# A change to a kernel

A Trainium2 kernel in raw Bass. Each change is traced through the code before it is run; then its result is given, and at the end why.

## The inputs

From the reference program:

~~~python
kernel_name = 'mk_rec_standalone_d1_rec_r8_9eeb9f'
~~~

The reference program's inputs, by name, type and shape:

~~~text
r_dx: float32 [512, 13]
r_sx: int32 [512, 26]
L0_rec_emb_table: float32 [26, 12500, 64]
L0_rec_att_w_W: float32 [64, 64]
L0_rec_att_w_b: float32 [64]
L0_rec_att_d_W: float32 [64, 1]
L0_rec_att_d_b: float32 [1]
L0_rec_bn_gamma: float32 [77]
L0_rec_bn_beta: float32 [77]
L0_rec_w1: float32 [77, 256]
L0_rec_b1: float32 [256]
L0_rec_w2: float32 [256, 128]
L0_rec_b2: float32 [128]
L0_rec_w3: float32 [128, 64]
L0_rec_b3: float32 [64]
L0_rec_wf: float32 [64, 1]
L0_rec_bf: float32 [1]
~~~

## The kernel

This version passes the check below. Parts that the changes do not touch are left out, as marked.

~~~python
import concourse.bass as bass
from concourse import mybir
from contextlib import ExitStack
F32 = mybir.dt.float32
I32 = mybir.dt.int32
ALU = mybir.AluOpType
ACT = mybir.ActivationFunctionType
AX = mybir.AxisListType
B, F, V, D, A, ND = 512, 26, 12500, 64, 64, 13
# ... lines 10 to 35 stand in the diff
        def sb(name, shape, dt=F32):
            return ctx.enter_context(nc.sbuf_tensor(name, shape, dt))
        def ps(name, shape):
            return ctx.enter_context(nc.psum_tensor(name, shape, F32))
        def sem(name):
            return ctx.enter_context(nc.semaphore(name))
        ident = sb("ident", [128, 128])
        att_w2 = sb("att_w2", [128, A])
        att_bias = sb("att_bias", [128, 1])
        att_d_slide = sb("att_d_slide", [128, 2 * (K - 1) + Q])
        score_bias = sb("score_bias", [128, 1])
        w1_sb = sb("w1_sb", [FEA, H1])
        w2_sb = sb("w2_sb", [128, H1 // 128, H2])
        w3_sb = sb("w3_sb", [H2, H3])
        wf_sb = sb("wf_sb", [H3, 1])
        b1_sb = sb("b1_sb", [128, H1 // 128])
        b2_sb = sb("b2_sb", [H2, 1])
        b3_sb = sb("b3_sb", [H3, 1])
        bf_sb = sb("bf_sb", [1, 1])
# ... lines 55 to 69 stand in the diff
        neg_max = sb("neg_max", [128, 2])
        expd = sb("expd", [128, NPAIR])
# ... lines 72 to 82 stand in the diff
        h1 = sb("h1", [128, H1 // 128, B])
        h2 = sb("h2", [H2, B])
        h3 = sb("h3", [H3, B])
        prob = sb("prob", [1, B])
        z_ps = ps("z_ps", [128, 4, 512])
        s_ps = ps("s_ps", [128, 512])
        g_ps = ps("g_ps", [128, 512])
        tr_ps = [ps(f"tr_ps{i}", [128, 512]) for i in range(2)]
        l2_ps, l3_ps = (g_ps, tr_ps[0]), (tr_ps[1], s_ps)
        sx_loaded = sem("sx_loaded")
        consts_made = sem("consts_made")
        zeros_made = sem("zeros_made")
        att_loaded = sem("att_loaded")
        dense_loaded = sem("dense_loaded")
# ... lines 97 to 103 stand in the diff
        z_ready = sem("z_ready")
        hid_ready = sem("hid_ready")
        scored = sem("scored")
        max_step = sem("max_step")
        exp_done = sem("exp_done")
        inv_done = sem("inv_done")
        skew_done = sem("skew_done")
# ... lines 111 to 117 stand in the diff
        dx_turned = sem("dx_turned")
        dx_ready = sem("dx_ready")
        feat_ready = sem("feat_ready")
        stats_done = sem("stats_done")
# ... lines 122 to 124 left out
        feat_n_ready = [sem(f"feat_n_ready{h}") for h in range(H)]
        l1_done = [sem(f"l1_done{h}") for h in range(H)]
        h1_ready = [[sem(f"h1_ready{h}{m}") for m in range(H1 // 128)] for h in range(H)]
        l2_done = [sem(f"l2_done{h}") for h in range(H)]
        h2_ready = [sem(f"h2_ready{h}") for h in range(H)]
        l3_done = [sem(f"l3_done{h}") for h in range(H)]
        h3_ready = [sem(f"h3_ready{h}") for h in range(H)]
# ... lines 132 to 168 stand in the diff
                sp.dma_start(att_bias[p:p + D, :], att_wb.rearrange("(a n) -> a n", n=1)).then_inc(att_loaded, 16)
            sp.wait_ge(zeros_made, 1)
            for h in range(H):
                p = h * D
                sp.dma_start(att_d_slide[p:p + D, 2 * (K - 1) + h:2 * (K - 1) + h + 1],
                             att_d).then_inc(att_loaded, 16)
            sp.dma_start(score_bias[:, :], att_db.partition_broadcast(128)).then_inc(att_loaded, 16)
            sp.dma_start(w1_sb[:, :], w1).then_inc(dense_loaded, 16)
            sp.dma_start(w2_sb[:, :, :], w2.rearrange("(m p) n -> p m n", p=128)).then_inc(dense_loaded, 16)
            sp.dma_start(w3_sb[:, :], w3).then_inc(dense_loaded, 16)
            sp.dma_start(wf_sb[:, :], wf).then_inc(dense_loaded, 16)
            for m in range(H1 // 128):
                sp.dma_start(b1_sb[:, m:m + 1],
                             b1[m * 128:(m + 1) * 128].rearrange("(p n) -> p n", n=1)).then_inc(dense_loaded, 16)
            sp.dma_start(b2_sb[:, :], b2.rearrange("(p n) -> p n", n=1)).then_inc(dense_loaded, 16)
            sp.dma_start(b3_sb[:, :], b3.rearrange("(p n) -> p n", n=1)).then_inc(dense_loaded, 16)
            sp.dma_start(bf_sb[:, :], bf.rearrange("(p n) -> p n", n=1)).then_inc(dense_loaded, 16)
# ... lines 186 to 236 stand in the diff
                    pe.wait_ge(prod_ready, (u + 1) * 2)
                if n >= 2:
                    pe.wait_ge(hid_ready, n - 1)
                cols = prod[:, u % PROD_RING, :, :].rearrange("p (k c) n -> p k (c n)", k=2)
                for h in range(H):
                    rows = slice(h * D, (h + 1) * D)
                    for kk in range(2):
# ... lines 244 to 277 stand in the diff
                        m = 4 * (n // 2 - lo) + 2 * h + n % 2
                        mm = nc.tensor.matmul(g_bank(q)[D * h:D * (h + 1), j * C * F:(j + 1) * C * F],
                                              emb[:, n, h, :],
# ... lines 281 to 328 stand in the diff
                for m in range(H1 // 128):
                    nc.tensor.matmul(z_ps[:, 2 * h + m, 0:BH], w1_sb[:, m * 128:(m + 1) * 128],
                                     feat_n[:, h * BH:(h + 1) * BH], start=True, stop=True).then_inc(l1_done[h], 1)
            for h in range(H):
                for m in range(H1 // 128):
                    pe.wait_ge(h1_ready[h][m], 1)
                    mm = nc.tensor.matmul(l2_ps[h][:, 0:BH], w2_sb[:, m, :], h1[:, m, h * BH:(h + 1) * BH],
                                          start=(m == 0), stop=(m == H1 // 128 - 1))
                mm.then_inc(l2_done[h], 1)
            for h in range(H):
                pe.wait_ge(h2_ready[h], 1)
                nc.tensor.matmul(l3_ps[h][0:H3, 0:BH], w3_sb[:, :], h2[:, h * BH:(h + 1) * BH],
                                 start=True, stop=True).then_inc(l3_done[h], 1)
            for h in range(H):
                pe.wait_ge(h3_ready[h], 1)
                nc.tensor.matmul(z_ps[0:1, h, 0:BH], wf_sb[:, :], h3[:, h * BH:(h + 1) * BH],
                                 start=True, stop=True).then_inc(logit_done[h], 1)
        @block.scalar
        def _(act):
            def spread(v):
# ... lines 349 to 356 stand in the diff
                    act.wait_ge(scored, u - (HID_RING - 1))
                act.wait_ge(z_ready, n + 1)
                nc.scalar.activation(hid[:, u % HID_RING, :, lo:lo + width],
                                     z_ps[:, 2 * (n % 2):2 * (n % 2) + 2, 0:width], ACT.Relu,
                                     bias=att_bias[:, :], scale=1.0).then_inc(hid_ready, 1)
            def exponentials(b):
                act.wait_ge(max_step, (b + 1) * 2)
                if b > 0:
# ... lines 365 to 390 stand in the diff
            def relu_bias(dst, src, bias, ready):
                nc.scalar.activation(dst, src, ACT.Relu, bias=bias, scale=1.0).then_inc(ready, 1)
            for h in range(H):
                act.wait_ge(l1_done[h], 1)
                relu_bias(h1[:, 0, h * BH:(h + 1) * BH], z_ps[:, 2 * h, 0:BH], b1_sb[:, 0:1], h1_ready[h][0])
            act.wait_ge(l2_done[1], 1)
            relu_bias(h2[:, BH:B], l2_ps[1][:, 0:BH], b2_sb[:, :], h2_ready[1])
            act.wait_ge(l3_done[1], 1)
# ... lines 399 to 428 stand in the diff
                if v >= PROD_RING:
                    dve.wait_ge(z_ready, (v - PROD_RING + 1) * NR)
                t = tr_ps[v % 2][:, :]
                left = bass.AP(t.tensor, t.offset, [list(t.ap)[0], [Q, X], [0, NDELTA], [1, F]])
                e = emb_t[:, v, :, :]
                right = bass.AP(e.tensor, e.offset + 1, [list(e.ap)[0], [FW, X], [1, NDELTA], [1, F]])
                slot = prod[:, v % PROD_RING, :, :]
                nc.vector.tensor_tensor(slot[:, :, 0:NFULL].rearrange("p x (s i) -> p x s i", i=F), left, right,
                                        ALU.mult).then_inc(prod_ready, 1)
                nc.vector.tensor_tensor(slot[:, :, NFULL:NPAIR],
                                        t[:, 0:X * Q].rearrange("p (x j) -> p x j", j=Q)[:, :, 0:F // 2],
                                        e[:, :, F // 2:F], ALU.mult).then_inc(prod_ready, 1)
            def maxima(b):
                dve.wait_ge(scored, BLOCKS[b][1])
                nc.vector.tensor_reduce(neg_max[:, 0:1], s_ps[:, 0:NPAIR], AX.X, ALU.max, negate=True).then_inc(max_step, 1)
                dve.wait_ge(max_step, b * 2 + 1)
                nc.vector.scalar_tensor_tensor(out=neg_max[:, 1:2], in0=neg_max[:, 0:1], scalar=score_bias[:, :],
                                               in1=score_bias[:, :], op0=ALU.subtract, op1=ALU.add).then_inc(max_step, 1)
            def weights(b):
                dve.wait_ge(exp_done, b + 1)
                nc.vector.reciprocal(denom[:, 1:2], denom[:, 0:1]).then_inc(inv_done, 1)
                dve.wait_ge(inv_done, b + 1)
                if b > 0:
                    dve.wait_ge(compact_ready, b)
                base = att_skew[:, :, :]
                part = list(base.ap)[0]
                full = bass.AP(base.tensor, base.offset + 1, [part, [1, NDELTA], [FW + 1, F]])
                half = bass.AP(base.tensor, base.offset + F // 2, [part, [FW + 1, F // 2]])
                nc.vector.tensor_scalar(full, expd[:, 0:NFULL].rearrange("p (s i) -> p s i", i=F),
# ... lines 458 to 467 stand in the diff
            def pooling(q):
# ... lines 469 to 486 stand in the diff
                dve.wait_ge(feat_ready, (t + 1) * H)
                for h in range(H):
# ... lines 489 to 526 stand in the diff
            nc.vector.reciprocal(bn_tmp[:, 1:2], bn_tmp[:, 0:1]).then_inc(bn_step, 1)
            dve.wait_ge(bn_step, 2)
            nc.vector.tensor_tensor(bn_tmp[:, 2:3], bn_tmp[:, 1:2], gamma_sb[:, :], ALU.mult).then_inc(bn_step, 1)
            nc.vector.tensor_scalar(bn_tmp[:, 3:4], bn_mv[:, 0:1], -1.0, None, ALU.mult).then_inc(neg_mean, 1)
            dve.wait_ge(neg_mean, 1)
            dve.wait_ge(bn_step, 3)
            nc.vector.scalar_tensor_tensor(out=bn_tmp[:, 4:5], in0=bn_tmp[:, 2:3], scalar=bn_tmp[:, 3:4],
                                           in1=beta_sb[:, :], op0=ALU.mult, op1=ALU.add).then_inc(bn_step, 1)
            dve.wait_ge(bn_step, 4)
            for h in range(H):
                nc.vector.tensor_scalar(feat_n[:, h * BH:(h + 1) * BH], feat[:, h * BH:(h + 1) * BH], bn_tmp[:, 2:3],
                                        bn_tmp[:, 4:5], ALU.mult, ALU.add).then_inc(feat_n_ready[h], 1)
            def relu_bias(dst, src, bias, ready):
                nc.vector.tensor_scalar(dst, src, bias, 0.0, ALU.add, ALU.max).then_inc(ready, 1)
            for h in range(H):
                dve.wait_ge(l1_done[h], 2)
                relu_bias(h1[:, 1, h * BH:(h + 1) * BH], z_ps[:, 2 * h + 1, 0:BH], b1_sb[:, 1:2], h1_ready[h][1])
            dve.wait_ge(l2_done[0], 1)
            relu_bias(h2[:, 0:BH], l2_ps[0][:, 0:BH], b2_sb[:, :], h2_ready[0])
            dve.wait_ge(l3_done[0], 1)
            relu_bias(h3[:, 0:BH], l3_ps[0][0:H3, 0:BH], b3_sb[:, :], h3_ready[0])
# ... lines 548 to 550 left out
def kernel(**inputs):
# ... lines 552 to 556 left out
    for name in _INS:
        a = np.ascontiguousarray(inputs[name])
        arrays[f"in_{name}"] = a
        args.append(nc.dram_tensor(f"in_{name}", a.shape, mybir.dt.from_np(a.dtype), kind="ExternalInput").ap())
    args.append(nc.dram_tensor("out_prob", (B,), F32, kind="ExternalOutput").ap())
# ... lines 562 to 564 left out
~~~

## The check

Each version is built for the chip and then run in the instruction-level simulator with its race detector on. The run must end, and the outputs must be finite and agree with the reference within bounds. A version can fail by a data race, a semaphore race, a deadlock, NaN or inf, wrong values, a read of memory that it has not written, or a refusal by the build. The simulator fills memory that was never written with NaN and refuses most reads of bytes that still belong to an earlier tile.

## Change 1, to the kernel above

~~~diff
--- before.py
+++ after.py
@@ -10,26 +10,43 @@
 H1, H2, H3 = 256, 128, 64
 FEA = D + ND
 EPS = 1e-5
-H, C, K, T = 2, 4, 16, 4
+H, C, K = 2, 4, 16
 BH = B // H
 Q = 32
 NDELTA = F // 2 - 1
 NFULL = NDELTA * F
 NPAIR = F * (F - 1) // 2
 FW = F + NDELTA
-NU = T * K // 2
+NS = 2
+KM = 26
+SPARE = Q - F
+EXTRA = KM * SPARE // F
+UM, UE = KM // 2, EXTRA // 2
+NU = NS * (UM + UE)
 X = 2 * C
 CS = NPAIR + 1
 UC = C * CS
 ROUNDS = ((0, 436), (436, 436), (872, 432))
 NR = len(ROUNDS)
 PROD_RING, HID_RING = 3, 2
-BLOCKS = ((0, 8), (8, 16), (16, 24), (24, 28), (28, 32))
+NG = NS * H * KM
+N_EXTRA = NS * H * C * EXTRA
+EXTRA_AT = (7, 13, 19, 25, 29, 31)
+MAIN_AT = tuple(v for v in range(NU) if v not in EXTRA_AT)
+NEEDS = tuple(s * UM + ((x + 1) * 2 * F - 1) // (2 * SPARE) for s in range(NS) for x in range(UE))
+BLOCKS = ((0, 6), (6, 12), (12, 18), (18, 24), (24, 28), (28, 32))
 LAST = len(BLOCKS) - 1
+NPOS = NU // 2
 NQ = NU // 2
-BATCH = 2 * 2 * C
-FIRST_ROWS = 32
-assert T * K * H * C == B and C * Q == 128 and H * D == 128 and NFULL + F // 2 == NPAIR
+BATCH = 2 * X
+GROUP_A = 224
+assert NU * X * H == B and C * Q == 128 and H * D == 128 and NFULL + F // 2 == NPAIR
+assert EXTRA * F == KM * SPARE and N_EXTRA + NG * C == B
+def column(v):
+    if v in EXTRA_AT:
+        n = EXTRA_AT.index(v)
+        return X * n if n < 4 else GROUP_A + 16 + X * (n - 4)
+    return 4 * X + X * MAIN_AT.index(v)
 def afm_kernel(nc, dx, sx, table, att_w, att_wb, att_d, att_db, gamma, beta,
                w1, b1, w2, b2, w3, b3, wf, bf, out):
     with ExitStack() as ctx:
@@ -55,15 +72,18 @@
         gamma_sb = sb("gamma_sb", [FEA, 1])
         beta_sb = sb("beta_sb", [FEA, 1])
         eps_sb = sb("eps_sb", [FEA, 1])
-        dx_rows = sb("dx_rows", [128, T, FEA])
-        sx_raw = sb("sx_raw", [128, C, F], I32)
-        field_base = sb("field_base", [128, F], I32)
-        sx_wrap = sb("sx_wrap", [128, C, F])
-        sx_pos = sb("sx_pos", [128, C, F])
-        sx_clip = sb("sx_clip", [128, C, F])
-        rows_f = sb("rows_f", [128, C, Q])
-        rows_all = sb("rows_all", [128, 128], I32)
-        emb = sb("emb", [128, T * K, H, D])
+        dx_rows = sb("dx_rows", [128, 2 * H, FEA])
+        sx_raw = sb("sx_raw", [NG, C, Q], I32)
+        field_flat = sb("field_flat", [1, EXTRA, F], I32)
+        field_base = sb("field_base", [128, Q], I32)
+        sx_wrap = sb("sx_wrap", [NG, C, Q])
+        sx_pos = sb("sx_pos", [NG, C, Q])
+        sx_clip = sb("sx_clip", [NG, C, Q])
+        rows_f = sb("rows_f", [NG, C, Q])
+        rows_all = sb("rows_all", [128, NG], I32)
+        emb = sb("emb", [128, 2 * NU, H, D])
+        extra_t = sb("extra_t", [128, NS, C, KM * SPARE])
+        extra_stage = sb("extra_stage", [128, 2, C, Q])
         emb_t = sb("emb_t", [128, NU, X, FW])
         prod = sb("prod", [128, PROD_RING, X, CS])
         hid = sb("hid", [128, HID_RING, H, UC])
@@ -72,11 +92,12 @@
         denom = sb("denom", [128, 2])
         att_skew = sb("att_skew", [128, F, FW])
         att_compact = sb("att_compact", [128, Q, F])
+        att_last = sb("att_last", [128, F, Q])
         att_diag = sb("att_diag", [128, 2, Q, C, F])
-        pooled_i = sb("pooled_i", [128, 2, BATCH, F])
+        pooled_i = sb("pooled_i", [128, 2 * BATCH, F])
         pooled = sb("pooled", [128, BH])
         feat = sb("feat", [FEA, B])
-        bn_raw = sb("bn_raw", [FEA, T * H, 6])
+        bn_raw = sb("bn_raw", [FEA, 2 * H, 6])
         bn_mv = sb("bn_mv", [FEA, 2])
         bn_tmp = sb("bn_tmp", [FEA, 5])
         feat_n = sb("feat_n", [FEA, B])
@@ -97,7 +118,13 @@
         rows_step = sem("rows_step")
         rows_turned = sem("rows_turned")
         rows_ready = sem("rows_ready")
-        gathered = [sem(f"gathered{u}") for u in range(NU)]
+        base_made = sem("base_made")
+        base_loaded = sem("base_loaded")
+        gathered = [sem(f"gathered{m}") for m in range(NS * UM)]
+        extra_ready = sem("extra_ready")
+        staged = sem("staged")
+        unturned = sem("unturned")
+        rows_back = sem("rows_back")
         turned = sem("turned")
         emb_t_ready = sem("emb_t_ready")
         prod_ready = sem("prod_ready")
@@ -111,7 +138,6 @@
         fold_done = sem("fold_done")
         diag_ready = sem("diag_ready")
         compact_ready = sem("compact_ready")
-        spread_ready = sem("spread_ready")
         g_ready = sem("g_ready")
         g_used = sem("g_used")
         pooled_done = sem("pooled_done")
@@ -132,37 +158,47 @@
         logit_done = [sem(f"logit_done{h}") for h in range(H)]
         prob_ready = sem("prob_ready")
         stored = sem("stored")
-        WARM_GATHER, WARM_SOFTMAX, WARM_NORM = 12, 16, 18
-        N_ATT, N_DENSE = 16 * 7, 16 * 13
-        DX_AT = 2
-        TURN_AT = {1: (0, 1), 2: (1, 1), 30: (29, 1), 31: (30, 1)}
-        for v in range(3, 30):
-            TURN_AT[v] = (v - 1, 0)
-        def turns_at(u, place):
-            return [v for v in range(1, NU) if TURN_AT[v] == (u, place)]
-        def block_of(u):
-            return next(b for b, (lo, hi) in enumerate(BLOCKS) if lo <= u < hi)
-        def block_ended(u):
-            return next((b for b, (_, hi) in enumerate(BLOCKS) if hi == u), None)
-        POOL_AT = {}
-        for b in range(LAST):
-            lo, hi = BLOCKS[b]
-            for i, q in enumerate(range(lo // 2, hi // 2)):
-                POOL_AT.setdefault(hi + 4 + i if b < LAST - 1 else NU, []).append(q)
-        LAST_Q = BLOCKS[LAST][0] // 2
-        OWN_Q = BLOCKS[LAST - 1][0] // 2
-        G_BANK = {OWN_Q: tr_ps[0][:, :], OWN_Q + 1: tr_ps[1][:, :], LAST_Q: z_ps[:, 0, :], LAST_Q + 1: z_ps[:, 1, :]}
-        WARM_BANK = z_ps[:, 3, :]
+        WARM_GATHER, WARM_SOFTMAX, WARM_NORM = 12, 12, 18
+        N_ATT, N_DENSE = 16 * 7, 16 * (11 + 6 * H)
+        TURN_AT = {1: (0, "T"), 2: (0, "P"), 3: (0, "E"), 4: (1, "P"), 5: (1, "E"), 6: (2, "P"), 7: (2, "E")}
+        for v in range(8, NU):
+            TURN_AT[v] = (v // 2 - 1, "P" if v in EXTRA_AT else "T")
+        TURN_AT[NU - 1] = (NPOS - 2, "E")
+        UNTURN_AT = {v: (v // 2 - 1, "T") for v in EXTRA_AT}
+        UNTURN_AT[EXTRA_AT[0]], UNTURN_AT[NU - 1] = (2, "P"), (NPOS - 2, "P")
+        STAGE_AT = {v: (v // 2 - 2, "E") for v in EXTRA_AT}
+        STAGE_AT[NU - 1] = (NPOS - 2, "T")
+        DX_PAIR = 2
+        POOL_AT = {(6, "P"): [0], (7, "P"): [1], (8, "P"): [2], (9, "P"): [3], (10, "P"): [4], (11, "P"): [5],
+                   (12, "P"): [6], (13, "T"): [7], (13, "P"): [8], (14, "P"): [9], (15, "T"): [10], (15, "P"): [11]}
+        OWN_Q, LAST_Q = BLOCKS[LAST - 1][0] // 2, BLOCKS[LAST][0] // 2
+        G_BANK = {10: tr_ps[0][:, :], 12: tr_ps[1][:, :], 13: g_ps[:, :]}
+        WARM_BANK = tr_ps[0][:, :]
+        def at(table, p, place):
+            return [v for v in sorted(table) if table[v] == (p, place)]
+        def block_of(v):
+            return next(b for b, (lo, hi) in enumerate(BLOCKS) if lo <= v < hi)
+        def block_ended(p):
+            return next((b for b, (_, hi) in enumerate(BLOCKS) if hi == 2 * p), None)
         def g_bank(q):
             return G_BANK.get(q, g_ps[:, :])
-        def diag_piece(copy, b, c, half, ready):
-            part = 2 * (BLOCKS[b][1] - BLOCKS[b][0])
-            quad, m = slice(Q * c, Q * (c + 1)), slice(half * part, (half + 1) * part)
-            copy(att_diag[quad, b % 2, m, c, :], att_compact[quad, m, :]).then_inc(ready, 1)
+        def diag_piece(copy, b, c, ready):
+            quad, m = slice(Q * c, Q * c + F), 4 * (BLOCKS[b][1] - BLOCKS[b][0])
+            copy(att_diag[quad, b % 2, 0:m, c, :], att_compact[quad, 0:m, :]).then_inc(ready, 16)
+        def extra_sx(i):
+            rows = sx[i * C * EXTRA:(i + 1) * C * EXTRA, :].rearrange("(c e) f -> c (e f)", c=C)
+            return rows.rearrange("c (k q) -> k c q", q=SPARE)
         block = ctx.enter_context(nc.Block())
         @block.sync
         def _(sp):
-            sp.dma_start(sx_raw[:, :, :], sx.rearrange("(g c) f -> g c f", c=C)).then_inc(sx_loaded, 16)
+            sp.dma_start(sx_raw[:, :, 0:F], sx[N_EXTRA:B, :].rearrange("(g c) f -> g c f", c=C)).then_inc(sx_loaded, 16)
+            for i in range(2):
+                sp.dma_start(sx_raw[i * KM:(i + 1) * KM, :, F:Q], extra_sx(i)).then_inc(sx_loaded, 16)
+            sp.wait_ge(base_made, 1)
+            for i in range(NS * H):
+                sp.dma_start(field_base[i * KM:(i + 1) * KM, F:Q],
+                             field_flat[:, :, :].rearrange("a e f -> a (e f)").rearrange("a (k q) -> a k q", q=SPARE)
+                             ).then_inc(base_loaded, 16)
             for h in range(H):
                 p = h * D
                 sp.dma_start(att_w2[p:p + D, :], att_w).then_inc(att_loaded, 16)
@@ -186,51 +222,77 @@
             sp.dma_start(gamma_sb[:, :], gamma.rearrange("(p n) -> p n", n=1)).then_inc(dense_loaded, 16)
             sp.dma_start(beta_sb[:, :], beta.rearrange("(p n) -> p n", n=1)).then_inc(dense_loaded, 16)
             sp.wait_ge(zeros_made, 2)
-            for hh in range(2):
-                sp.dma_start(dx_rows[:, 2 * hh:2 * hh + 2, D:FEA],
-                             dx.rearrange("(t p) n -> p t n", p=128)[:, 2 * hh:2 * hh + 2, :]).then_inc(dense_loaded, 16)
-            for b in range(LAST):
+            for h in range(H):
+                for i, lo, hi in ((0, 0, 24), (1, 24, 32), (1, 240, 256)):
+                    first = 0 if lo != 240 else 2
+                    rows = dx[(i * H + h) * C * EXTRA:(i * H + h + 1) * C * EXTRA, :].rearrange("(c e) n -> e c n", c=C)
+                    sp.dma_start(dx_rows[lo % 128:lo % 128 + hi - lo, 2 * h + lo // 128, D:FEA],
+                                 rows[first:first + (hi - lo) // C, :, :]).then_inc(dense_loaded, 16)
+                for i, lo, hi in ((0, 32, 128), (0, 128, 136), (1, 136, 240)):
+                    row = N_EXTRA + (i * H + h) * KM * C + lo - (32, 136)[i]
+                    sp.dma_start(dx_rows[lo % 128:lo % 128 + hi - lo, 2 * h + lo // 128, D:FEA],
+                                 dx[row:row + hi - lo, :]).then_inc(dense_loaded, 16)
+            for b in range(LAST - 1):
                 sp.wait_ge(compact_ready, b + 1)
                 if b == 0:
-                    sp.wait_ge(zeros_made, 5)
+                    sp.wait_ge(zeros_made, 6)
                 elif b > 1:
                     sp.wait_ge(g_ready, BLOCKS[b - 1][0] // 2)
-                used = 4 * (BLOCKS[b][1] - BLOCKS[b][0])
                 for c in range(C):
-                    quad = slice(Q * c, Q * (c + 1))
-                    sp.dma_start(att_diag[quad, b % 2, 0:used, c, :], att_compact[quad, 0:used, :]).then_inc(diag_ready, 16)
+                    diag_piece(sp.dma_start, b, c, diag_ready)
             sp.wait_ge(prob_ready, H)
-            sp.dma_start(out.rearrange("(a n) -> a n", a=1), prob[:, :]).then_inc(stored, 16)
-            sp.wait_ge(stored, 16)
+            p2 = prob[:, :].rearrange("a (h n) -> a h n", h=H)
+            main = out[N_EXTRA:B].rearrange("(a s h n) -> a s h n", a=1, s=NS, h=H)
+            for i, lo in ((0, 32), (1, 136)):
+                sp.dma_start(main[:, i], p2[:, :, lo:lo + KM * C]).then_inc(stored, 16)
+            extra = out[0:N_EXTRA].rearrange("(a s h c e) -> a s h e c", a=1, s=NS, h=H, c=C)
+            for h in range(H):
+                for i, first, lo, hi in ((0, 0, 0, 24), (1, 0, 24, 32), (1, 2, 240, 256)):
+                    sp.dma_start(extra[:, i, h, first:first + (hi - lo) // C, :],
+                                 p2[:, h, lo:hi].rearrange("a (e c) -> a e c", c=C),
+                                 allow_slow_non_contiguous=True).then_inc(stored, 16)
+            sp.wait_ge(stored, 16 * (NS + 3 * H))
         @block.gpsimd
         def _(pool):
-            nc.gpsimd.iota(field_base[:, :], pattern=[[V, F]], base=0, channel_multiplier=0).then_inc(consts_made, 1)
+            nc.gpsimd.iota(field_flat[:, :, :], pattern=[[0, EXTRA], [V, F]], base=0, channel_multiplier=0).then_inc(base_made, 1)
+            nc.gpsimd.iota(field_base[:, 0:F], pattern=[[V, F]], base=0, channel_multiplier=0).then_inc(consts_made, 1)
             nc.gpsimd.memset(ident[:, :], 0.0).then_inc(consts_made, 1)
             nc.gpsimd.memset(eps_sb[:, :], EPS).then_inc(consts_made, 1)
             pool.wait_ge(consts_made, 3)
             nc.gpsimd.affine_select(out=ident[:, :], in_=ident[:, :], compare_op=ALU.not_equal, fill=1.0,
                                     base=0, pattern=[[-1, 128]], channel_multiplier=1).then_inc(consts_made, 1)
-            for n in range(T * K):
-                for h in range(H):
-                    g = n * H + h
-                    if g == 0:
-                        pool.wait_ge(rows_ready, 1)
-                    elif g == FIRST_ROWS:
-                        pool.wait_ge(rows_ready, 2)
-                    nc.gpsimd.indirect_dma_start(
-                        emb[:, n, h, :], None, table.rearrange("f v d -> (f v) d"),
-                        bass.IndirectOffsetOnAxis(ap=rows_all[:, g:g + 1], axis=0),
-                    ).then_inc(gathered[n // 2], 16)
+            for m, v in enumerate(MAIN_AT):
+                for kk in range(2):
+                    for h in range(H):
+                        g = (m // UM * H + h) * KM + 2 * (m % UM) + kk
+                        if (m, kk, h) == (0, 0, 0):
+                            pool.wait_ge(rows_ready, 1)
+                        elif (m, kk, h) == (UM, 0, 0):
+                            pool.wait_ge(rows_ready, 2)
+                        nc.gpsimd.indirect_dma_start(
+                            emb[:, 2 * v + kk, h, :], None, table.rearrange("f v d -> (f v) d"),
+                            bass.IndirectOffsetOnAxis(ap=rows_all[:, g:g + 1], axis=0),
+                        ).then_inc(gathered[m], 16)
         @block.tensor
         def _(pe):
             def turn(v):
-                pe.wait_ge(gathered[v], 2 * H * 16)
+                if v in EXTRA_AT:
+                    pe.wait_ge(rows_back, EXTRA_AT.index(v) + 1)
+                else:
+                    pe.wait_ge(gathered[MAIN_AT.index(v)], 2 * H * 16)
                 if v >= 2:
                     pe.wait_ge(prod_ready, (v - 1) * 2)
                 for kk in range(2):
                     last = nc.tensor.transpose(tr_ps[v % 2][:, kk * 128:(kk + 1) * 128],
                                                emb[:, 2 * v + kk, :, :].rearrange("p h d -> p (h d)"), ident[:, :])
                 last.then_inc(turned, 1)
+            def unturn(v):
+                pe.wait_ge(staged, EXTRA_AT.index(v) + 1)
+                pe.wait_ge(prod_ready, (v - 1) * 2)
+                for kk in range(2):
+                    last = nc.tensor.transpose(tr_ps[v % 2][:, kk * 128:(kk + 1) * 128],
+                                               extra_stage[:, kk, :, :].rearrange("p c j -> p (c j)"), ident[:, :])
+                last.then_inc(unturned, 1)
             def hidden(u, r):
                 n, (lo, width) = u * NR + r, ROUNDS[r]
                 if r == 0:
@@ -244,34 +306,32 @@
                         mm = nc.tensor.matmul(z_ps[kk * A:(kk + 1) * A, 2 * (n % 2) + h, 0:width], att_w2[rows, :],
                                               cols[rows, kk, lo:lo + width], start=True, stop=True)
                 mm.then_inc(z_ready, 1)
-            def scores(u, h):
+            def scores(u):
                 b = block_of(u)
                 lo, hi = BLOCKS[b]
-                if h == 0:
-                    pe.wait_ge(hid_ready, (u + 1) * NR)
-                    if u == lo and b > 0:
-                        pe.wait_ge(exp_done, b)
-                w = 2 * (u - lo) + h
-                for c in range(C):
-                    mm = nc.tensor.matmul(s_ps[Q * c:Q * (c + 1), 0:NPAIR],
-                                          att_d_slide[:, 2 * (K - 1 - w):2 * (K - 1 - w) + Q],
-                                          hid[:, u % HID_RING, h, c * CS:c * CS + NPAIR],
-                                          start=(u == lo and h == 0), stop=(u == hi - 1 and h == 1))
-                if h == 1:
-                    mm.then_inc(scored, 1)
+                pe.wait_ge(hid_ready, (u + 1) * NR)
+                if u == lo and b > 0:
+                    pe.wait_ge(exp_done, b)
+                for h in range(H):
+                    w = 2 * (u - lo) + h
+                    for c in range(C):
+                        mm = nc.tensor.matmul(s_ps[Q * c:Q * (c + 1), 0:NPAIR],
+                                              att_d_slide[:, 2 * (K - 1 - w):2 * (K - 1 - w) + Q],
+                                              hid[:, u % HID_RING, h, c * CS:c * CS + NPAIR],
+                                              start=(u == lo and h == 0), stop=(u == hi - 1 and h == 1))
+                mm.then_inc(scored, 1)
             def pool_batch(q):
                 b = block_of(2 * q)
                 lo = BLOCKS[b][0]
-                if b == LAST:
-                    pe.wait_ge(spread_ready, 2 * C)
-                else:
-                    pe.wait_ge(diag_ready, (b + 1) * 16 * C)
+                pe.wait_ge(diag_ready, (b + 1) * 16 * C)
                 if q == 0:
                     pe.wait_ge(dx_ready, 1)
-                elif q < OWN_Q:
-                    pe.wait_ge(g_used, q)
-                elif q < LAST_Q:
+                elif q == 10:
+                    pe.wait_ge(prod_ready, (NU - 1) * 2)
+                elif q == 12:
                     pe.wait_ge(prod_ready, NU * 2)
+                else:
+                    pe.wait_ge(g_used, {11: 10, 13: 12}.get(q, q))
                 for j in range(4):
                     n = 4 * q + j
                     for h in range(H):
@@ -281,48 +341,64 @@
                                               att_diag[:, b % 2, m, :, :].rearrange("p c i -> p (c i)"),
                                               start=True, stop=True)
                 mm.then_inc(g_ready, 1)
+            def pool_last():
+                lo, hi = BLOCKS[LAST]
+                pe.wait_ge(compact_ready, LAST + 1)
+                for n in range(2 * lo, 2 * hi):
+                    for h in range(H):
+                        m = 4 * (n // 2 - lo) + 2 * h + n % 2
+                        for c in range(C):
+                            j = (n - 2 * lo) * F
+                            mm = nc.tensor.matmul(z_ps[D * h:D * (h + 1), c, j:j + F], emb[Q * c:Q * c + F, n, h, :],
+                                                  att_last[Q * c:Q * c + F, :, m], start=True, stop=True)
+                mm.then_inc(g_ready, 1)
             def turn_dx():
                 pe.wait_ge(dense_loaded, N_DENSE)
-                for t in range(T):
+                for t in range(2 * H):
                     mm = nc.tensor.transpose(g_ps[0:FEA, t * 128:(t + 1) * 128], dx_rows[:, t, :], ident[:, :])
                 mm.then_inc(dx_turned, 1)
             def keep_warm(n, bank):
                 for _ in range(n):
                     nc.tensor.matmul(bank[:, 0:128], ident[:, :], ident[:, :], start=True, stop=True)
+            def at_place(p, place):
+                for v in at(TURN_AT, p, place):
+                    if UNTURN_AT.get(v) == (p, place):
+                        unturn(v)
+                    turn(v)
+                for v in at(UNTURN_AT, p, place):
+                    if TURN_AT[v] != (p, place):
+                        unturn(v)
+                for q in POOL_AT.get((p, place), ()):
+                    pool_batch(q)
             pe.wait_ge(consts_made, 4)
-            pe.wait_ge(rows_step, 5)
-            nc.tensor.transpose(tr_ps[1][:, 0:128], rows_f[:, :, :].rearrange("p c j -> p (c j)"),
-                                ident[:, :]).then_inc(rows_turned, 1)
+            pe.wait_ge(rows_step, 4)
+            nc.tensor.transpose(tr_ps[1][:, 0:NG], rows_f[:, :, :].rearrange("p c j -> p (c j)"),
+                                ident[0:NG, 0:NG]).then_inc(rows_turned, 1)
             keep_warm(WARM_GATHER, z_ps[:, 0, :])
             pe.wait_ge(rows_ready, 2)
             turn(0)
             pe.wait_ge(att_loaded, N_ATT)
-            for u in range(NU):
-                late = u > 0 and block_ended(u) is None and u - 1 in [lo for lo, _ in BLOCKS]
-                for v in turns_at(u, 0):
-                    turn(v)
+            for p in range(NPOS):
+                u = 2 * p
                 hidden(u, 0)
-                for v in turns_at(u, 1):
-                    turn(v)
-                if u > 0 and not late:
-                    scores(u - 1, 0)
                 hidden(u, 1)
                 if u > 0:
-                    scores(u - 1, 0 if late else 1)
+                    scores(u - 1)
+                at_place(p, "T")
                 hidden(u, 2)
-                if late:
-                    scores(u - 1, 1)
-                if u == DX_AT:
+                hidden(u + 1, 0)
+                at_place(p, "P")
+                if p == DX_PAIR:
                     turn_dx()
-                for q in POOL_AT.get(u, ()):
-                    pool_batch(q)
-            scores(NU - 1, 0)
-            scores(NU - 1, 1)
-            for q in POOL_AT[NU]:
+                hidden(u + 1, 1)
+                hidden(u + 1, 2)
+                scores(u)
+                at_place(p, "E")
+            scores(NU - 1)
+            for q in range(OWN_Q, LAST_Q):
                 pool_batch(q)
             keep_warm(WARM_SOFTMAX, WARM_BANK)
-            for q in range(LAST_Q, NQ):
-                pool_batch(q)
+            pool_last()
             keep_warm(WARM_NORM, WARM_BANK)
             for h in range(H):
                 pe.wait_ge(feat_n_ready[h], 1)
@@ -349,8 +425,25 @@
                 act.wait_ge(turned, v + 1)
                 src = tr_ps[v % 2][:, 0:X * Q].rearrange("p (x j) -> p x j", j=Q)
                 dst = emb_t[:, v, :, :]
-                nc.scalar.copy(dst[:, :, 0:Q], src).then_inc(emb_t_ready, 1)
-                nc.scalar.copy(dst[:, :, Q:FW], src[:, :, Q - F:FW - F]).then_inc(emb_t_ready, 1)
+                nc.scalar.copy(dst[:, :, 0:F], src[:, :, 0:F]).then_inc(emb_t_ready, 1)
+                nc.scalar.copy(dst[:, :, F:FW], src[:, :, 0:FW - F]).then_inc(emb_t_ready, 1)
+            def spread_extra(v):
+                s, k = divmod(2 * MAIN_AT.index(v), KM)
+                src = tr_ps[v % 2][:, 0:X * Q].rearrange("p (k c j) -> p k c j", c=C, j=Q)[:, :, :, F:Q]
+                dst = extra_t[:, s, :, k * SPARE:(k + 2) * SPARE].rearrange("p c (k q) -> p k c q", q=SPARE)
+                nc.scalar.copy(dst, src).then_inc(extra_ready, 1)
+            def stage(v):
+                n = EXTRA_AT.index(v)
+                act.wait_ge(extra_ready, NEEDS[n] + 1)
+                if n > 0:
+                    act.wait_ge(unturned, n)
+                s, x = divmod(n, UE)
+                src = extra_t[:, s, :, 2 * x * F:2 * (x + 1) * F].rearrange("p c (k j) -> p k c j", j=F)
+                nc.scalar.copy(extra_stage[:, :, :, 0:F], src).then_inc(staged, 1)
+            def rows_again(v):
+                act.wait_ge(unturned, EXTRA_AT.index(v) + 1)
+                nc.scalar.copy(emb[:, 2 * v:2 * v + 2, :, :].rearrange("p k h d -> p (k h d)"),
+                               tr_ps[v % 2][:, 0:2 * 128]).then_inc(rows_back, 1)
             def relu(u, r):
                 n, (lo, width) = u * NR + r, ROUNDS[r]
                 if r == 0 and u >= HID_RING:
@@ -365,26 +458,39 @@
                     act.wait_ge(skew_done, b * 2)
                 nc.scalar.activation(expd[:, :], s_ps[:, 0:NPAIR], ACT.Exp, bias=neg_max[:, 1:2], scale=1.0,
                                      accum_out=denom[:, 0:1]).then_inc(exp_done, 1)
+            def at_place(p, place):
+                for v in at(TURN_AT, p, place):
+                    spread(v)
+                    if v not in EXTRA_AT:
+                        spread_extra(v)
+                for v in at(UNTURN_AT, p, place):
+                    rows_again(v)
+                for v in at(STAGE_AT, p, place):
+                    stage(v)
+            for i in range(2, NS * H):
+                act.dma_start(sx_raw[i * KM:(i + 1) * KM, :, F:Q], extra_sx(i)).then_inc(sx_loaded, 16)
             nc.scalar.preload_act_table(ACT.Exp)
+            act.wait_ge(zeros_made, 5)
             spread(0)
+            spread_extra(0)
             act.wait_ge(att_loaded, N_ATT)
-            for u in range(NU):
-                ended = block_ended(u - 1)
-                for v in turns_at(u, 0):
-                    spread(v)
+            for p in range(NPOS):
+                u = 2 * p
                 relu(u, 0)
-                for v in turns_at(u, 1):
-                    spread(v)
-                if ended is not None:
-                    exponentials(ended)
                 relu(u, 1)
+                at_place(p, "T")
+                if block_ended(p) is not None:
+                    exponentials(block_ended(p))
                 relu(u, 2)
+                relu(u + 1, 0)
+                at_place(p, "P")
+                relu(u + 1, 1)
+                relu(u + 1, 2)
+                at_place(p, "E")
+            act.wait_ge(compact_ready, LAST)
+            for c in range(C // 2):
+                diag_piece(nc.scalar.copy, LAST - 1, c, diag_ready)
             exponentials(LAST)
-            act.wait_ge(compact_ready, LAST + 1)
-            act.wait_ge(g_ready, OWN_Q)
-            for c in range(C // 2):
-                for half in range(2):
-                    diag_piece(nc.scalar.copy, LAST, c, half, spread_ready)
             act.wait_ge(bn_step, 1)
             nc.scalar.activation(bn_tmp[:, 0:1], bn_mv[:, 1:2], ACT.Sqrt, bias=eps_sb[:, :], scale=1.0).then_inc(std_done, 1)
             nc.scalar.preload_act_table(ACT.Sigmoid)
@@ -399,30 +505,29 @@
             relu_bias(h3[:, BH:B], l3_ps[1][0:H3, 0:BH], b3_sb[:, :], h3_ready[1])
             for h in range(H):
                 act.wait_ge(logit_done[h], 1)
-                nc.scalar.activation(prob[:, :].rearrange("a (n h c) -> a h n c", h=H, c=C)[:, h],
-                                     z_ps[0:1, h, 0:BH].rearrange("a (n c) -> a n c", c=C), ACT.Sigmoid,
+                nc.scalar.activation(prob[:, h * BH:(h + 1) * BH], z_ps[0:1, h, 0:BH], ACT.Sigmoid,
                                      bias=bf_sb[:, :], scale=1.0).then_inc(prob_ready, 1)
         @block.vector
         def _(dve):
             for tile in (att_d_slide[:, :], dx_rows[:, :, 0:D], att_skew[:, :, :]):
                 nc.vector.memset(tile, 0.0).then_inc(zeros_made, 1)
-            dve.wait_ge(sx_loaded, 16)
-            dve.wait_ge(consts_made, 1)
+            dve.wait_ge(sx_loaded, 16 * (1 + NS * H))
             nc.vector.tensor_scalar(sx_wrap[:, :, :], sx_raw[:, :, :], 0.0, float(V), ALU.is_lt, ALU.mult).then_inc(rows_step, 1)
             dve.wait_ge(rows_step, 1)
             nc.vector.tensor_tensor(sx_pos[:, :, :], sx_raw[:, :, :], sx_wrap[:, :, :], ALU.add).then_inc(rows_step, 1)
             dve.wait_ge(rows_step, 2)
             nc.vector.tensor_scalar(sx_clip[:, :, :], sx_pos[:, :, :], 0.0, float(V - 1), ALU.max, ALU.min).then_inc(rows_step, 1)
             dve.wait_ge(rows_step, 3)
-            base = field_base[:, :].rearrange("p (a f) -> p a f", a=1)
-            nc.vector.tensor_tensor(rows_f[:, :, 0:F], sx_clip[:, :, :], base.broadcast_to([128, C, F]),
+            dve.wait_ge(consts_made, 1)
+            dve.wait_ge(base_loaded, 16 * NS * H)
+            base = field_base[0:NG, :].rearrange("p (a j) -> p a j", a=1)
+            nc.vector.tensor_tensor(rows_f[:, :, :], sx_clip[:, :, :], base.broadcast_to([NG, C, Q]),
                                     ALU.add).then_inc(rows_step, 1)
-            nc.vector.tensor_tensor(rows_f[:, :, F:Q], sx_clip[:, :, 0:Q - F],
-                                    base[:, :, 0:Q - F].broadcast_to([128, C, Q - F]), ALU.add).then_inc(rows_step, 1)
             dve.wait_ge(rows_turned, 1)
-            nc.vector.tensor_copy(rows_all[:, 0:FIRST_ROWS], tr_ps[1][:, 0:FIRST_ROWS]).then_inc(rows_ready, 1)
-            nc.vector.tensor_copy(rows_all[:, FIRST_ROWS:128], tr_ps[1][:, FIRST_ROWS:128]).then_inc(rows_ready, 1)
+            nc.vector.tensor_copy(rows_all[:, 0:H * KM], tr_ps[1][:, 0:H * KM]).then_inc(rows_ready, 1)
+            nc.vector.tensor_copy(rows_all[:, H * KM:NG], tr_ps[1][:, H * KM:NG]).then_inc(rows_ready, 1)
             nc.vector.memset(prod[:, :, :, NPAIR:CS], 0.0).then_inc(zeros_made, 1)
+            nc.vector.memset(extra_stage[:, :, :, F:Q], 0.0).then_inc(zeros_made, 1)
             nc.vector.memset(att_diag[:, :, :, :, :], 0.0).then_inc(zeros_made, 1)
             def products(v):
                 dve.wait_ge(emb_t_ready, (v + 1) * 2)
@@ -458,10 +563,13 @@
                                         denom[:, 1:2], None, ALU.mult).then_inc(skew_done, 1)
                 nc.vector.tensor_scalar(half, expd[:, NFULL:NPAIR], denom[:, 1:2], None, ALU.mult).then_inc(skew_done, 1)
                 dve.wait_ge(skew_done, (b + 1) * 2)
-                lo = Q - NDELTA
-                nc.vector.tensor_copy(att_skew[:, lo:F, Q - F:FW - F], att_skew[:, lo:F, Q:FW]).then_inc(fold_done, 1)
+                lo = F - NDELTA
+                nc.vector.tensor_copy(att_skew[:, lo:F, 0:FW - F], att_skew[:, lo:F, F:FW]).then_inc(fold_done, 1)
             def compact(b):
                 dve.wait_ge(fold_done, b + 1)
+                if b == LAST:
+                    nc.vector.transpose(att_last[:, :, :], att_skew[:, :, 0:Q]).then_inc(compact_ready, 1)
+                    return
                 if b > 0:
                     dve.wait_ge(diag_ready, b * 16 * C)
                 nc.vector.transpose(att_compact[:, :, :].rearrange("p m i -> p i m"), att_skew[:, :, 0:Q]).then_inc(compact_ready, 1)
@@ -469,18 +577,33 @@
                 dve.wait_ge(g_ready, q + 1)
                 if q >= 2:
                     dve.wait_ge(pooled_done, q - 1)
+                half = pooled_i[:, q % 2 * BATCH:(q % 2 + 1) * BATCH, :]
                 e = emb_t[:, 2 * q:2 * q + 2, :, 0:F].rearrange("p u x j -> p (u x) j")
-                nc.vector.tensor_tensor(pooled_i[:, q % 2, :, :],
-                                        g_bank(q)[:, 0:BATCH * F].rearrange("p (x i) -> p x i", i=F), e,
+                nc.vector.tensor_tensor(half, g_bank(q)[:, 0:BATCH * F].rearrange("p (x i) -> p x i", i=F), e,
                                         ALU.mult).then_inc(g_used, 1)
                 dve.wait_ge(g_used, q + 1)
-                nc.vector.tensor_reduce(pooled[:, q * BATCH:(q + 1) * BATCH], pooled_i[:, q % 2, :, :],
+                first, step = column(2 * q), column(2 * q + 1) - column(2 * q)
+                base = pooled[:, first:first + 1]
+                dst = bass.AP(base.tensor, base.offset, [list(base.ap)[0], [step, 2], [1, X]])
+                nc.vector.tensor_reduce(dst, half.rearrange("p (u x) i -> p u x i", x=X), AX.X, ALU.add).then_inc(pooled_done, 1)
+            def pooling_last():
+                lo, hi = BLOCKS[LAST]
+                dve.wait_ge(g_ready, LAST_Q + 1)
+                dve.wait_ge(pooled_done, LAST_Q)
+                nk = 2 * (hi - lo)
+                e = emb_t[:, lo:hi, :, 0:F].rearrange("p u (k c) j -> p (u k) c j", c=C)
+                g = z_ps[:, :, 0:nk * F].rearrange("p c (n i) -> p n c i", i=F)
+                nc.vector.tensor_tensor(pooled_i[:, :, :].rearrange("p (n c) i -> p n c i", c=C), g, e, ALU.mult).then_inc(g_used, 1)
+                dve.wait_ge(g_used, LAST_Q + 1)
+                base = pooled[:, GROUP_A:GROUP_A + 1]
+                dst = bass.AP(base.tensor, base.offset, [list(base.ap)[0], [X, 2], [2 * X, 2], [1, X]])
+                nc.vector.tensor_reduce(dst, pooled_i[:, :, :].rearrange("p (t w x) i -> p t w x i", t=2, x=X),
                                         AX.X, ALU.add).then_inc(pooled_done, 1)
             feat_h = feat[:, :].rearrange("p (h n) -> p h n", h=H)
-            GROUP = BH // T
+            GROUPS = ((0, GROUP_A), (GROUP_A, BH))
             def statistics(t):
-                dve.wait_ge(pooled_done, (t + 1) * NQ // T)
-                cols = slice(t * GROUP, (t + 1) * GROUP)
+                dve.wait_ge(pooled_done, LAST_Q + t)
+                cols = slice(*GROUPS[t])
                 for h in range(H):
                     nc.vector.tensor_copy(feat_h[0:D, h, cols], pooled[h * D:(h + 1) * D, cols]).then_inc(feat_ready, 1)
                 dve.wait_ge(dx_ready, 1)
@@ -489,38 +612,37 @@
                     nc.vector.bn_stats(bn_raw[:, t * H + h, :], feat_h[:, h, cols]).then_inc(stats_done, 1)
             dve.wait_ge(zeros_made, 4)
             products(0)
-            for u in range(NU):
-                for q in POOL_AT.get(u - 1, ()):
+            for p in range(NPOS):
+                for q in POOL_AT.get((p - 1, "P"), ()):
+                    if q != 9:
+                        pooling(q)
+                if block_ended(p) is not None:
+                    maxima(block_ended(p))
+                if block_ended(p - 1) is not None:
+                    weights(block_ended(p - 1))
+                    compact(block_ended(p - 1))
+                for q in POOL_AT.get((p, "T"), ()):
                     pooling(q)
-                    if q % (NQ // T) == NQ // T - 1:
-                        statistics(q // (NQ // T))
-                if u + 1 < NU:
-                    products(u + 1)
-                if u == DX_AT:
+                for v in [v for v in range(1, NU) if TURN_AT[v][0] == p]:
+                    if v == NU - 1:
+                        pooling(9)
+                    products(v)
+                if p == DX_PAIR:
                     dve.wait_ge(dx_turned, 1)
-                    nc.vector.tensor_copy(feat[D:FEA, :].rearrange("p (h n c) -> p h n c", h=H, c=C),
-                                          g_ps[D:FEA, :].rearrange("p (n h c) -> p h n c", h=H, c=C)).then_inc(dx_ready, 1)
-                if block_ended(u) is not None:
-                    maxima(block_ended(u))
-                if block_ended(u - 1) is not None:
-                    weights(block_ended(u - 1))
-                    compact(block_ended(u - 1))
-            for q in POOL_AT[NU - 1] + POOL_AT[NU]:
-                pooling(q)
-                if q % (NQ // T) == NQ // T - 1:
-                    statistics(q // (NQ // T))
+                    nc.vector.tensor_copy(feat[D:FEA, :], g_ps[D:FEA, :]).then_inc(dx_ready, 1)
+            for c in range(C // 2, C):
+                dve.wait_ge(compact_ready, LAST)
+                diag_piece(nc.vector.tensor_copy, LAST - 1, c, diag_ready)
+            pooling(11)
             maxima(LAST)
+            pooling(OWN_Q)
             weights(LAST)
             compact(LAST)
-            dve.wait_ge(compact_ready, LAST + 1)
-            dve.wait_ge(g_ready, OWN_Q)
-            for c in range(C // 2, C):
-                for half in range(2):
-                    diag_piece(nc.vector.tensor_copy, LAST, c, half, spread_ready)
-            for q in range(LAST_Q, NQ):
-                pooling(q)
-            statistics(T - 1)
-            dve.wait_ge(stats_done, T * H)
+            pooling(OWN_Q + 1)
+            statistics(0)
+            pooling_last()
+            statistics(1)
+            dve.wait_ge(stats_done, 2 * H)
             nc.vector.bn_aggr(bn_mv[:, :], bn_raw[:, :, :].rearrange("p t s -> p (t s)")).then_inc(bn_step, 1)
             dve.wait_ge(std_done, 1)
             dve.wait_ge(dense_loaded, N_DENSE)
~~~

### Trace

1. Hunks in order.
- Constants: two supergroups, main and extra units, six blocks, `column`.
- Buffers: `sx_raw`/`rows_f` become [104, 4, 32]; `extra_t`, `extra_stage`, `att_last` are new.
- Semaphores: `base_made`, `base_loaded`, `extra_ready`, `staged`, `unturned`, `rows_back` are new; `spread_ready` goes.
- Tables and `diag_piece` (increment 16).
- SP loads of `sx`, `field_base`, `dx` and the stores of `out`.
- Pool gathers over `MAIN_AT`.
- PE `unturn`, `pool_last` and a paired loop.
- ACT `spread_extra`, `stage`, `rows_again`.
- DVE index chain, `pooling_last`, `statistics`, loop order.

2. Numbers. EXTRA = 26*6//26 = 6, UM = 13, UE = 3, NU = 32, NG = 104, N_EXTRA = 96; 96 + 416 = 512. `MAIN_AT` has 26 entries and v=30 is the last. Both asserts hold.

3. Loads. `sx_raw` columns 0:26 come from one DMA and columns 26:32 from four (two SP, two ACT); DVE waits 80. `field_base` is iota plus four DMAs, waited by `consts_made` 1 and `base_loaded` 64. All 104 rows are written before the add. `rows_step` ends at 4, which PE waits for. `dense_loaded`: 11 + 12 = 23 matches `N_DENSE`. The `dx_rows` pieces 0-24, 24-32, 32-128 and 128-136, 136-240, 240-256 cover both tiles. Some DMAs pair [24, 13] with [6, 4, 13]: equal element counts, and no printed line refuses that.

4. Space. Large buffers: emb 32768, emb_t 38912, prod 31296, att_diag 26624, hid 20864, extra_t 4992, and the rest, about 195 KB against about 213 KB usable. Not near the limit.

5. Are extra rows ready in time? `NEEDS` = 4, 8, 12, 17, 21, 25. v=7 needs main index 4 (v=4, turned at (1,"P")) and is staged at (1,"E"). v=29 needs index 21 (v=24, (11,"T")), staged at (12,"E"). v=31 needs index 25 (v=30); both fall at (14,"T"), where ACT runs the spread before the stage. `act.wait_ge(unturned, n)` closes overwriting. The pad of `extra_stage` is zeroed as the fifth `zeros_made`, and ACT waits 5.

6. Can a turn overwrite `tr_ps` while `spread_extra` reads it? `turn(v)` waits `prod_ready`, which covers only the two `emb_t` copies. For turn(2) at (0,"P"), hidden(1,0) (n=3) first waits `hid_ready` 2, and those relus follow spread_extra(0) on ACT. For turn(9), hidden(6,1) (n=19) waits 18, beyond (2,"E"). For pool_batch(10) on `tr_ps[0]`, hidden(30,1) (n=91) waits 90, after spread_extra(30). ACT is a strict FIFO, so these order the read before the write.

7. Does `spread_extra(v)` overlap DVE `products(v)` on one bank? `products` waits `emb_t_ready` (v+1)*2, met before `spread_extra` finishes, and both read `tr_ps[v%2]`. No write is involved, so values in a read/read model cannot differ; yet the Trainium skill states that ScalarE and VectorE reads of one bank and quadrant collide on silicon. Whether the simulator's detector counts two reads is not shown. This remains a live risk, not a shown failure.

8. Extra turn. `unturn(13)` at (5,"T") waits `prod_ready` 24, i.e. products(11). `rows_again` copies to `emb`, and `turn(13)` waits `rows_back` 2. For v=31: stage (14,"T"), unturn (14,"P"), turn (14,"E"), with ACT in the same order. No cycle.

9. Loop progress. p=0: turn(1) needs nothing from products; turn(2) needs products(0); turn(3) needs products(1). p=6: turns 14 and 15 need products 12 and 13, both in DVE trip 5. Blocks end at p = 3, 6, 9, 12, 14, 16: scores(2p-1) precede the turns, `maxima` follows, ACT computes the exponential after "T", and scores(2p) wait for it. p=13: pooling(6), weights(3), compact(3), pooling(7), then products 28 and 29; pool_batch(8) waits `g_used` 8 from pooling(7). p=14: pooling(9) stands before products(31), while pool_batch(9) at "P" needs `diag_ready` 256 and `g_used` 9. Each trip can advance.

10. `att_diag` reuse. SP covers blocks 0-3 with the `g_ready` waits. Block 4 is copied by ACT and DVE into half 0, formerly block 2's, whose last batch is q=8. The old `g_ready` wait is gone, but DVE runs pooling(8) (wait `g_ready` 9) before compact(4), and both copies wait `compact_ready` 5. `diag_ready` sums to 5*64 = 320, the full total, so no partial mix satisfies the wait.

11. Skew. Rows 14..25 fold columns 26..37 into 0..11. Columns 26..31 land in partitions 26..31 of each quadrant, which `diag_piece` leaves out, so those rows of `att_diag` stay zero against the finite spare rows of `emb`.

12. Banks at the end. q=10 uses tr0 after `prod_ready` 62; q=11 uses g after `g_used` 10; q=12 uses tr1 after 64; q=13 uses g after 12. Warming on tr0 follows pool_batch(13), hence pooling(10). `pool_last` puts row tile c in bank c of `z_ps`, so different row tiles never share a bank; scores(31) waited for all relus. K = 26 starts at 0/32/64/96. `pooling_last` waits `g_ready` 15 and `pooled_done` 14.

13. Columns. v=28, 30, 29, 31 map to 224, 232, 240, 248; the pattern [8,2],[16,2],[1,8] gives 224, 240, 232, 248 in v order, which matches. For q=3 the step is 0-80 = -80, inside `pooled`. Extras sit at e*4+c, matching "(c e) n -> e c n" and the stores; `stored` counts 2+6. Statistics cover 224 and 32 columns; how `bn_aggr` weights unequal groups the Trainium skill does not say, though six values per group leave room for counts.

14. Weighing. No missing write, cycle or misplaced column appears. The riskiest new access is `spread_extra` on `tr_ps`: against PE writes it is closed by `pe.wait_ge(hid_ready, n - 1)`, against DVE reads it is unordered but read/read. A pass is expected, with the bank conflict as the main alternative.

Verdict before the run: it passes the check (chance of passing: 62 in 100).

### Result

The version failed with a data race.

~~~text
PsumBankConflict: PSUM bank conflict (core 0): DVE READ(tr_ps0) and the earlier Activation READ(tr_ps0) both use PSUM bank 6, partitions 0-31, and nothing orders them: the earlier instruction is Activation instruction #5 and engine DVE is only synchronized with Activation instructions through #4.
Prior Instruction I-1692 : ACT TensorCopy out=[dt.float32@extra_t_set:[[1248, 128], [6, 2], [156, 4], [1, 6]]] in=[dt.float32@tr_ps0_set+26:[[512, 128], [32, 8], [1, 6]]]  update:S[extra_ready]++1
Current Instruction I-2121 : DVE TensorTensor wait:S[emb_t_ready]>=2 out=[dt.float32@prod_set:[[7824, 128], [326, 8], [1, 312]]] in=[dt.float32@tr_ps0_set:[[512, 128], [32, 8], [0, 12], [1, 26]], dt.float32@emb_t_set+1:[[9728, 128], [38, 8], [1, 12], [1, 26]]] op=AluOpType.mult  update:S[prod_ready]++1
~~~

## Trying a fix

Step 7 found this: the added `spread_extra(0)` reads bank 6 as Activation #5, while `products(0)` is released by `emb_t_ready` 2, which orders DVE only through #4. The repair must make each main unit's products wait for its own `extra_ready` count.

~~~diff
--- before.py
+++ after.py
@@ -532,4 +532,6 @@
             def products(v):
                 dve.wait_ge(emb_t_ready, (v + 1) * 2)
+                if v in MAIN_AT:
+                    dve.wait_ge(extra_ready, MAIN_AT.index(v) + 1)
                 if v >= PROD_RING:
                     dve.wait_ge(z_ready, (v - PROD_RING + 1) * NR)
~~~

ACT spreads units in ascending order, so count `MAIN_AT.index(v) + 1` names exactly `spread_extra(v)`. That copy follows `spread(v)` with no further wait, so no cycle arises. An extra unit's only ACT reads beyond the `emb_t` copies are in `rows_again`, before its turn. The wait also orders later `turn` and `pool_batch(10)` writes through `prod_ready`. The main risk is another fault that this early stop hid, such as wrong statistics over unequal groups. Chance of passing: 83 in 100.

The patched version passed the check.

The run confirms that the added order clears the conflict and that no other fault reached this check; the patched version was not run on a chip. The patch cures the fault. It gives up only the overlap of `spread_extra(v)` with `products(v)`, which was the conflict itself, and keeps the whole change. Extra units get no new wait, and no other printed place needs one for this pair. The bank and the instruction number that the try puts under step 7 come from the message. Its "must" is too strict: any order between the two reads would do, and the wait on `extra_ready` is one way to make it.

## Why change 1 failed

The rule that decides the case is in the Trainium skill's page "PSUM — Partial Sum Buffer": two engines on one bank and 32-partition quadrant need an order between them, reads against reads included. In the kernel before the change every printed `spread` read was counted in `emb_t_ready`, which protected the bank.

On a chip, reads that overlap in this way raise the collision error, and the colliding readers mostly get wrong data, by that page.

The trace in hindsight. Step 7 found the pair, stating that `products` "waits `emb_t_ready` (v+1)*2, met before `spread_extra` finishes". It then took "No write is involved, so values in a read/read model cannot differ" as a comfort and left open whether the check counts reads. Step 14 ranked the pair below a pass.

The skill's statement cited in the same step already settles that read against read is a conflict, and the check includes a race detector. At v=0 the pair is unordered by the code itself, not by timing: nothing but `emb_t_ready` ties `products(0)` to ACT's reads of the bank, and that count leaves `spread_extra(0)` out. This should have made a failure the forecast.

Step 6 also errs on `turn(9)`. The previous unit in `tr_ps[1]` is v=7, an extra unit with no `spread_extra`. `hid_ready` 18 comes from `relu(5, 2)`, which ACT issues before `at_place(2, "E")`, so it is not "beyond (2,"E")". The reads of `spread(7)` are covered instead by `pe.wait_ge(prod_ready, (v - 1) * 2)` through `products(7)`. Its conclusion about PE writes stands.

To carry over. When a change adds an access to a PSUM bank and quadrant that another engine also uses, check that the two accesses are ordered, in either direction, by a wait that covers the earlier of the two, directly or through another engine. Two unordered reads of one bank and quadrant by two engines are a conflict even with no write.
